# A change to a kernel

A Trainium2 kernel in raw Bass. Each change is traced through the code before it is run; then its result is given, and at the end why.

## The inputs

The reference program's inputs, by name, type and shape:

~~~text
L0_attn_x: float32 [4, 512, 128]
L0_attn_Wq: float32 [128, 128]
L0_attn_Wk: float32 [8, 128]
L0_attn_Wv: float32 [8, 128]
L0_attn_Wf: float32 [128, 128]
L0_attn_bf: float32 [128]
L0_ffn_gate_kernel: float32 [128, 16]
L0_ffn_gate_bias: float32 [16]
L0_ffn_w_gate: float32 [16, 128, 64]
L0_ffn_w_up: float32 [16, 128, 64]
L0_ffn_w_down: float32 [16, 64, 128]
L0_ffn_sw_gate: float32 [128, 128]
L0_ffn_sw_up: float32 [128, 128]
L0_ffn_sw_down: float32 [128, 128]
~~~

## The kernel

This version passes the check below. Parts that the changes do not touch are left out, as marked.

~~~python
from contextlib import ExitStack
import concourse.bass as bass
from concourse import mybir
ALU = mybir.AluOpType
ACT = mybir.ActivationFunctionType
AX = mybir.AxisListType
F32 = mybir.dt.float32
F32R = mybir.dt.float32r
P = 128
NB, SEQ, D = 4, 512, 128
NT = SEQ // P
E, M = 16, 64
CH = E * M // P + 1
NP2 = CH - 1
GROUPS, TOP_GROUPS, TOP_K, ROUTE_SCALE = 4, 2, 4, 2.5
HD, WINDOW = 8, 32
NH = D // HD
EPS = 1e-5
BR = P // 2 + 1
UNITS = 2 * NB
PICKED = -1e30
MASKED = -2.0 ** 100
G4 = 4
NG = NB * G4
B32, B64 = SEQ // 32, SEQ // 64
W32, W64 = 96, 128
PAD = 32
KROW = SEQ + 2 * PAD
PARTS = 3 * HD
KQ = 98
HID_LAG, DOWN_LAG = 3, 5
RING, CRING = 8, 8
PASS = NB * CH
SLOTS = PASS + DOWN_LAG
FFN1, ATTN, FFN2 = 0, 1, 2
def timeline():
    order = [(FFN1, s) for s in range(PASS)]
    late = [(FFN1, s) for s in range(PASS, SLOTS)]
    for t in range(NG + 3):
        order.append((ATTN, t))
        order += late[2 * t:2 * t + 2]
    order += [(FFN2, 0), (ATTN, NG + 3)]
    order += [(FFN2, s) for s in range(1, SLOTS)]
    return order
TIMELINE = timeline()
X_STATS = {(FFN1, 0): 1, (FFN1, 7): 2, (FFN1, 16): 3, (ATTN, 9): 4, (ATTN, 14): 5, (FFN2, 7): 6, (FFN2, 16): 7}
X_NORM = {(FFN1, 2): 1, (FFN1, 9): 2, (FFN1, 18): 3, (ATTN, 11): 4, (ATTN, 16): 5, (FFN2, 9): 6, (FFN2, 18): 7}
X_COLUMNS = {(FFN1, 3): 1, (FFN1, 10): 2, (FFN1, 19): 3, (ATTN, 12): 4, (FFN2, 1): 5, (FFN2, 10): 6, (FFN2, 19): 7}
LOGITS = {(FFN1, 4): 1, (FFN1, 11): 2, (FFN1, 20): 3, (ATTN, 13): 4, (FFN2, 2): 5, (FFN2, 11): 6, (FFN2, 20): 7}
ROUTE_STEPS = 21
ROUTE = {(FFN1, 0): (0, 0, 6), (FFN1, 1): (0, 6, 12), (FFN1, 2): (0, 12, 17), (FFN1, 3): (0, 17, 21),
         (FFN1, 5): (1, 0, 6), (FFN1, 6): (1, 6, 12), (FFN1, 7): (1, 12, 17), (FFN1, 8): (1, 17, 21),
         (ATTN, 14): (4, 0, 7), (ATTN, 15): (4, 7, 14), (ATTN, 16): (4, 14, 21)}
for _kind, _first in ((FFN1, 2), (FFN2, 5)):
    for _r in range(_first, _first + 2 + (_kind == FFN2)):
        _s = 3 + CH * (_r - _first) + (CH if _kind == FFN1 else 0)
        for _i, (_a, _b) in enumerate(((0, 4), (4, 8), (8, 12), (12, 16), (16, 21))):
            ROUTE[(_kind, _s + _i)] = (_r, _a, _b)
COMB = {(FFN1, 4): 0, (FFN1, 9): 1, (FFN1, 17): 2, (FFN1, 26): 3, (ATTN, 17): 4, (FFN2, 8): 5, (FFN2, 17): 6,
        (FFN2, 26): 7}
Y_COPY = {(FFN1, 15): 0, (FFN1, 24): 1, (FFN1, 33): 2, (ATTN, 3): 3, (FFN2, 15): 4, (FFN2, 24): 5, (FFN2, 33): 6}
Y_ROWS = {(FFN1, 16): 0, (FFN1, 25): 1, (FFN1, 34): 2, (ATTN, 3): 3, (FFN2, 16): 4, (FFN2, 25): 5, (FFN2, 34): 6}
XA_STATS = {(FFN1, 19): 0, (FFN1, 30): 1, (ATTN, 1): 2, (ATTN, 5): 3}
XA_NORM = {(FFN1, 20): 0, (FFN1, 31): 1, (ATTN, 2): 2, (ATTN, 6): 3}
XA_COLUMNS = {(FFN1, 22): 0, (ATTN, 0): 1, (ATTN, 4): 2, (ATTN, 8): 3}
Q_PROJ = {(FFN1, 24): 0, (ATTN, 1): 1, (ATTN, 5): 2, (ATTN, 9): 3}
KV_PROJ = {(FFN1, 25): 0, (ATTN, 1): 1, (ATTN, 5): 2, (ATTN, 9): 3}
V_ROWS = {(FFN1, 27): 0, (ATTN, 2): 1, (ATTN, 6): 2, (ATTN, 10): 3}
Q_SPREAD = {(FFN1, 32): (0, 0), (FFN1, 34): (0, 1), (ATTN, 3): (1, 0), (ATTN, 4): (1, 1), (ATTN, 7): (2, 0),
            (ATTN, 8): (2, 1), (ATTN, 11): (3, 0), (ATTN, 12): (3, 1)}
PROJECT = {(ATTN, 7): 0, (ATTN, 11): 1, (ATTN, 15): 2, (ATTN, 19): 3}
def hids(n):
    return sum(1 for m in range(n + 1) if m % CH < NP2)
FIRST_DELAY = (3, 2, 2, 1, 1)
def chunks(kind, s, lag):
    if kind == ATTN:
        return []
    first = PASS if kind == FFN2 else 0
    def slot(n):
        return n - first + lag + (FIRST_DELAY[n] if lag and n < len(FIRST_DELAY) else 0)
    return [n for n in range(first, first + PASS) if slot(n) == s]
def windows(row, start, count, step, width):
    return bass.AP(tensor=row.tensor, offset=row.offset + start, ap=[list(row.ap[0]), [step, count], [1, width]])
def macaron(nc, x, wg, wu, wd, gk, gbias, wq, wkv, wf, bias_in, ones_in, ident_in, tri_in, mask32_in, qrows_in,
            krows_in, out):
    ctx = ExitStack()
    with ctx:
        def sb(name, shape, dt=F32):
            return ctx.enter_context(nc.sbuf_tensor(name, shape, dt))
        def ps(name, shape):
            return ctx.enter_context(nc.psum_tensor(name, shape, F32))
        def sem(name):
            return ctx.enter_context(nc.semaphore(name))
        X = sb("X", [P, NB, NT, D])
# ... lines 95 to 101 left out
        wkv_hi, wkv_lo = sb("wkv_hi", [P, P], F32R), sb("wkv_lo", [P, P], F32R)
        wf_sb = sb("wf_sb", [P, 2, D])
        bias_raw, bias_parts = sb("bias_raw", [BR, D]), sb("bias_parts", [BR, D], F32R)
        ones_raw, ones_rows = sb("ones_raw", [BR, P]), sb("ones_rows", [BR, P], F32R)
        ident = sb("ident", [P, P])
        tri = sb("tri", [P, GROUPS, GROUPS])
        half, eps, minus = sb("half", [P, NT]), sb("eps", [P, NT]), sb("minus", [P, NT])
        zeros = sb("zeros", [2 * PARTS, 2 * PAD])
        stats, mv = sb("stats", [P, NT, 6]), sb("mv", [P, NT, 2])
        var_eps, rstd = sb("var_eps", [P, NT]), sb("rstd", [P, NT])
        minus_mean, shift = sb("minus_mean", [P, NT]), sb("shift", [P, NT])
        xn = sb("xn", [P, NT, D])
        xt_hi, xt_lo = sb("xt_hi", [P, 2, SEQ], F32R), sb("xt_lo", [P, 2, SEQ], F32R)
        r_exp, r_logit_lo, r_logit = sb("r_exp", [P, NT, E]), sb("r_logit_lo", [P, NT, E]), sb("r_logit", [P, NT, E])
        r_den, r_score, r_choice = sb("r_den", [P, NT, E]), sb("r_score", [P, NT, E]), sb("r_choice", [P, NT, E])
        r_pair = sb("r_pair", [P, NT * GROUPS, 6])
        r_group = sb("r_group", [P, NT, GROUPS])
# ... lines 119 to 128 left out
        c_all = sb("c_all", [P, CRING, SEQ])
        ring = sb("ring", [P, RING, SEQ])
        y_sb = sb("y_sb", [P, SEQ])
        astats, amv = sb("astats", [P, NT, 6]), sb("amv", [P, NT, 2])
        avar_eps, arstd = sb("avar_eps", [P, NT]), sb("arstd", [P, NT])
# ... lines 134 to 155 left out
        pG, pU = ps("pG", [P, 2, SEQ]), ps("pU", [P, 2, SEQ])
        pY = ps("pY", [P, 2, SEQ])
        p0, p1 = ps("p0", [P, SEQ]), ps("p1", [P, SEQ])
        comb_dram = nc.dram_tensor("comb_dram", (2, E, SEQ), F32, kind="Internal").ap()
        q_dram = nc.dram_tensor("q_dram", (2, NH, PARTS, SEQ), F32, kind="Internal").ap()
        k_dram = nc.dram_tensor("k_dram", (2, PARTS, KROW), F32, kind="Internal").ap()
        mask32_dram = nc.dram_tensor("mask32_dram", (32, 3, W32), F32, kind="Internal").ap()
        qrows_dram = nc.dram_tensor("qrows_dram", (KQ - 2 - PARTS, 64), F32, kind="Internal").ap()
        krows_dram = nc.dram_tensor("krows_dram", (KQ - PARTS, 3, W64), F32, kind="Internal").ap()
        eye32_dram = nc.dram_tensor("eye32_dram", (32, 32), F32, kind="Internal").ap()
        x_in = [sem(f"x_in{b}") for b in range(NB)]
        wg_in, wu_in, wd_in = ([sem(f"{w}_in{i}") for i in range(3)] for w in ("wg", "wu", "wd"))
        ident_in_done, gk_in, route_in, attn_w_in, out_done = (
            sem(n) for n in ("ident_in_done", "gk_in", "route_in", "attn_w_in", "out_done"))
        rows_moved, rows_in, pads_in = sem("rows_moved"), sem("rows_in"), sem("pads_in")
        zeroed, diag_zeroed, pads_zeroed, v_zeroed = (
            sem(n) for n in ("zeroed", "diag_zeroed", "pads_zeroed", "v_zeroed"))
        gk_hi_done, gk_lo_done = sem("gk_hi_done"), sem("gk_lo_done")
        w_hi_done, w_lo_dve, w_lo_pool = sem("w_hi_done"), sem("w_lo_dve"), sem("w_lo_pool")
        wq_scaled_done, attn_hi_done, attn_lo_done = sem("wq_scaled_done"), sem("attn_hi_done"), sem("attn_lo_done")
        bias_hi_done, bias_lo_done = sem("bias_hi_done"), sem("bias_lo_done")
        stats_done, mv_done, eps_done, rstd_done, minus_done, shift_done, xn_done = (
            sem(n) for n in ("stats_done", "mv_done", "eps_done", "rstd_done", "minus_done", "shift_done", "xn_done"))
        xt_psum, xt_hi_done, xt_lo_done = sem("xt_psum"), sem("xt_hi_done"), sem("xt_lo_done")
        logits_psum, logits_lo_done, logits_done = sem("logits_psum"), sem("logits_lo_done"), sem("logits_done")
        gate_exp_done, route_step = sem("gate_exp_done"), sem("route_step")
        comb_psum, comb_t_done, comb_stored = sem("comb_psum"), sem("comb_t_done"), sem("comb_stored")
        c_in = [sem(f"c_in{e}") for e in range(CRING)]
        g_psum, u_psum, silu_done, gu_done = sem("g_psum"), sem("u_psum"), sem("silu_done"), sem("gu_done")
        hid_done, down_done = sem("hid_done"), sem("down_done")
        y_copied, y_back, x_added = sem("y_copied"), sem("y_back"), sem("x_added")
        astats_done, amv_done, aeps_done, arstd_done, acentred_done, axn_done = (
            sem(n) for n in ("astats_done", "amv_done", "aeps_done", "arstd_done", "acentred_done", "axn_done"))
        xa_psum, xa_hi_done, xa_lo_done = sem("xa_psum"), sem("xa_hi_done"), sem("xa_lo_done")
        q_psum, q_hi_done, q_lo_done = sem("q_psum"), sem("q_hi_done"), sem("q_lo_done")
# ... lines 191 to 204 left out
        def wait(eng, s, n):
            if n > 0:
                eng.wait_ge(s, n)
        def third(w, i):
            return w[:, i * 3 * P:(i + 1) * 3 * P]
        block = ctx.enter_context(nc.Block())
        @block.sync
        def _(sp):
# ... lines 213 to 226 left out
            def combine_weights(r):
                sp.wait_ge(comb_t_done, r + 1)
                sp.dma_start(comb_dram[r % 2], comb_t[:]).then_inc(comb_stored, 16)
                sp.wait_ge(comb_stored, 16 * (r + 1))
                for e in range(NP2):
                    if r > 0:
                        sp.wait_ge(hid_done, hids(CH * (r - 1) + e))
                    sp.dma_start(c_all[:, e], comb_dram[r % 2, 2 * e:2 * e + 2].unsqueeze(0)
                                 .to_broadcast([M, 2, SEQ])).then_inc(c_in[e], 16)
            def store_q(a):
                dst = q_dram[a % 2]
                if a >= 2:
                    for g in (G4 * a - 6, G4 * a - 5):
                        sp.wait_ge(q_t_in[g % 2], 16 * (g // 2 + 1))
                sp.wait_ge(q_hi_done, a + 1)
                sp.dma_start(dst[:, 0:HD], q_hi[:].bitcast(F32)).then_inc(q_stored, 16)
                sp.dma_start(dst[:, HD:2 * HD], q_hi[:].bitcast(F32)).then_inc(q_stored, 16)
                sp.wait_ge(q_lo_done, a + 1)
                sp.dma_start(dst[:, 2 * HD:3 * HD], q_lo[:].bitcast(F32)).then_inc(q_stored, 16)
            def store_k(a):
                dst = k_dram[a % 2, :, PAD:PAD + SEQ]
                if a >= 2:
                    sp.wait_ge(k_t_in[G4 - 1], 16 * (a - 1))
                sp.wait_ge(k_hi_done, a + 1)
                sp.dma_start(dst[0:HD], k_hi[:].bitcast(F32)).then_inc(k_stored, 16)
                sp.dma_start(dst[2 * HD:3 * HD], k_hi[:].bitcast(F32)).then_inc(k_stored, 16)
                sp.wait_ge(k_lo_done, a + 1)
                sp.dma_start(dst[HD:2 * HD], k_lo[:].bitcast(F32)).then_inc(k_stored, 16)
            def load_k_diag(a, h):
                sp.wait_ge(k_stored, 48 * (a + 1))
                if a > 0:
                    sp.wait_ge(s_psum, 2 * (G4 * (a - 1) + 2 * h + 2))
                for j in range(4):
                    sp.dma_start(k_diag[PARTS * j:PARTS * (j + 1), h, :, j, :].bitcast(F32),
                                 windows(k_dram[a % 2], 32 * h * B32 // 2, B32 // 2, 32, W32))\
                        .then_inc(k_diag_in[h], 16)
            def load_q_stage(a):
                sp.wait_ge(q_stored, 48 * (a + 1))
                wait(sp, q_rep_done, 2 * a)
                rows = q_dram[a % 2].rearrange("(c j) r t -> j r c t", j=4)
                for j in range(4):
                    sp.dma_start(q_stage[PARTS * j:PARTS * (j + 1)].bitcast(F32), rows[j]).then_inc(q_stage_in, 16)
            def load_q_t(n):
                a, g = divmod(n, G4)
                sp.wait_ge(q_stored, 48 * (a + 1))
                if n > 1:
                    sp.wait_ge(st_psum, 4 * (n - 1))
                sp.dma_start(q_t[0:PARTS, n % 2].bitcast(F32), q_dram[a % 2].rearrange("h r t -> r h t")
                             [:, :, P * g:P * (g + 1)]).then_inc(q_t_in[n % 2], 16)
            def load_k_t(a, g):
                sp.wait_ge(k_stored, 48 * (a + 1))
                if a > 0:
                    sp.wait_ge(st_psum, 4 * (G4 * (a - 1) + g + 1))
                sp.dma_start(k_t[0:PARTS, 2 * g:2 * g + 2].bitcast(F32),
                             windows(k_dram[a % 2], P * g, 2, 64, W64)).then_inc(k_t_in[g], 16)
            def store_out(b):
                sp.wait_ge(x_added, NB + b + 1)
                sp.dma_start(out_t[b], X[:, b]).then_inc(out_done, 16)
# ... lines 285 to 297 left out
            sp.wait_ge(rows_moved, 4 * 16)
            sp.wait_ge(pads_zeroed, 1)
            k_all = k_dram.rearrange("u r t -> (u r) t")
            sp.dma_start(windows(k_all, 0, 2, PAD + SEQ, PAD), zeros[:].rearrange("p (s k) -> p s k", s=2))\
# ... lines 302 to 308 left out
            combine_weights(2)
            sp.wait_ge(diag_zeroed, 1)
            sp.dma_start(q_rep[4 * PARTS:P].bitcast(F32).rearrange("p h b c q -> p (h b c) q"),
                         eye32_dram.unsqueeze(1).to_broadcast([32, 4 * B32, 32])).then_inc(rows_in, 16)
# ... lines 313 to 363 left out
                tiles = slice(h * NT // 2, (h + 1) * NT // 2)
                sp.dma_start(out_t[NB - 1][:, tiles], X[:, NB - 1, tiles]).then_inc(out_done, 16)
            sp.wait_ge(out_done, 16 * (NB + 1))
        @block.gpsimd
        def _(pool):
            pool.memset(half[:], -0.5).then_inc(zeroed, 1)
            pool.memset(eps[:], EPS).then_inc(zeroed, 1)
            pool.memset(minus[:], -1.0).then_inc(zeroed, 1)
            pool.memset(r_masked[:], PICKED).then_inc(zeroed, 1)
            pool.memset(comb[:], 0.0).then_inc(zeroed, 1)
            def rstd_of(r):
                pool.wait_ge(mv_done, NT * (r + 1))
                pool.tensor_tensor(var_eps[:], mv[:, :, 1], eps[:], ALU.add).then_inc(eps_done, 1)
                wait(pool, xn_done, NT * r)
                pool.tensor_tensor(minus_mean[:], mv[:, :, 0], minus[:], ALU.mult).then_inc(minus_done, 1)
                pool.wait_ge(eps_done, r + 1)
                pool.tensor_tensor(rstd[:], var_eps[:], half[:], ALU.pow).then_inc(rstd_done, 1)
                pool.wait_ge(rstd_done, r + 1)
                pool.wait_ge(minus_done, r + 1)
                pool.tensor_tensor(shift[:], minus_mean[:], rstd[:], ALU.mult).then_inc(shift_done, 1)
            def normalize_attention(a):
                pool.wait_ge(amv_done, NT * (a + 1))
                pool.tensor_tensor(avar_eps[:], amv[:, :, 1], eps[:], ALU.add).then_inc(aeps_done, 1)
                wait(pool, xa_psum, a)
                pool.tensor_tensor(axn[:], X[:, a], amv[:, :, 0:1].to_broadcast([P, NT, D]), ALU.subtract)\
                    .then_inc(acentred_done, 1)
                pool.wait_ge(aeps_done, a + 1)
                pool.tensor_tensor(arstd[:], avar_eps[:], half[:], ALU.pow).then_inc(arstd_done, 1)
                pool.wait_ge(arstd_done, a + 1)
                pool.wait_ge(acentred_done, a + 1)
                pool.tensor_tensor(axn[:], axn[:], arstd[:].unsqueeze(2).to_broadcast([P, NT, D]), ALU.mult)\
                    .then_inc(axn_done, 1)
            def hid(n):
                pool.wait_ge(gu_done, n + 1)
                pool.wait_ge(c_in[n % CH], 16 * (n // CH + 1))
                pool.tensor_tensor(ring[:, n % RING], ring[:, n % RING], c_all[:, n % CH], ALU.mult)\
                    .then_inc(hid_done, 1)
            def max_rows(n):
                pool.wait_ge(m_t_done, n + 1)
                wait(pool, st_psum, 4 * (n - 1))
                for part in range(2):
                    pool.dma_start(q_t[KQ - 2 + part:KQ - 1 + part, n % 2].bitcast(F32)
                                   .rearrange("p h t -> p (h t)").rearrange("p (r q) -> p r q", q=32),
                                   max_t[part:P:2, n % 2]).then_inc(m_in[n % 2], 16)
            def spread_q(a, h):
                pool.wait_ge(q_stage_in, 64 * (a + 1))
                if a > 0:
                    pool.wait_ge(s_psum, 2 * (G4 * (a - 1) + 2 * h + 2))
                pool.tensor_copy(q_rep[0:4 * PARTS, h].rearrange("p b c q -> p c b q"),
                                 q_stage[:, :, SEQ // 2 * h:SEQ // 2 * (h + 1)].bitcast(F32)
                                 .rearrange("p c (b q) -> p c b q", q=32)).then_inc(q_rep_done, 1)
            pool.wait_ge(zeroed, 5)
            rstd_of(0)
            pool.memset(zeros[:], 0.0).then_inc(pads_zeroed, 1)
            pool.memset(k_diag[:].bitcast(F32), 0.0).then_inc(diag_zeroed, 1)
            pool.memset(v_one[:], 0.0).then_inc(zeroed, 1)
            pool.wait_ge(zeroed, 6)
            pool.memset(v_one[:, :, :, HD:HD + 1], 1.0).then_inc(zeroed, 1)
            for i in (1, 2):
                pool.wait_ge(w_hi_done, 2 * i + 1)
                pool.tensor_tensor(third(wg_lo, i), third(wg_raw, i), third(wg_hi, i).bitcast(F32), ALU.subtract)\
                    .then_inc(w_lo_pool, 1)
            for slot in TIMELINE:
                kind, t = slot
                if slot in X_STATS:
                    rstd_of(X_STATS[slot])
                for n in chunks(kind, t, HID_LAG):
                    if n % CH < NP2:
                        hid(n)
                if slot in XA_NORM:
                    normalize_attention(XA_NORM[slot])
                if kind == ATTN and 1 <= t <= NG:
# ... lines 436 to 439 left out
        def _(act):
            def normalize(r):
                act.wait_ge(shift_done, r + 1)
                wait(act, xt_psum, r)
                for t in range(NT):
                    act.activation(xn[:, t], X[:, r % NB, t], ACT.Identity, bias=shift[:, t:t + 1],
                                   scale=rstd[:, t:t + 1]).then_inc(xn_done, 1)
            def columns_hi(r):
                act.wait_ge(xt_psum, r + 1)
                wait(act, u_psum, CH * (r - 1))
                act.activation(xt_hi[:, r % 2], p0[:], ACT.Copy).then_inc(xt_hi_done, 1)
            def logits_lo(r):
                act.wait_ge(logits_psum, r + 1)
                act.activation(r_logit_lo[:], p0[:, 0:NT * 2 * E].rearrange("p (t h e) -> p t h e", t=NT, h=2)
                               [:, :, 1, :], ACT.Copy).then_inc(logits_lo_done, 1)
            def gate_exp(r):
                act.wait_ge(logits_done, r + 1)
                act.activation(r_exp[:], r_logit[:], ACT.Exp, scale=-1.0).then_inc(gate_exp_done, 1)
            def combine_columns(r):
                act.wait_ge(comb_psum, r + 1)
                wait(act, comb_stored, 16 * r)
                act.activation(comb_t[:], p1[0:E, :], ACT.Copy).then_inc(comb_t_done, 1)
            def silu(n):
                act.wait_ge(g_psum, n + 1)
                wait(act, down_done, n - RING + 1)
                act.activation(ring[:, n % RING], pG[:, n % 2], ACT.Silu).then_inc(silu_done, 1)
            def copy_y(u):
                act.wait_ge(down_done, CH * (u + 1))
                wait(act, y_back, u)
                act.activation(y_sb[:], pY[:, u % 2], ACT.Copy).then_inc(y_copied, 1)
            def attention_weights():
                act.wait_ge(attn_w_in, 5 * 16)
                act.mul(wq_scaled, wq_raw, float(HD) ** -0.5).then_inc(wq_scaled_done, 1)
                act.activation(wkv_hi[:], wkv_raw, ACT.Copy).then_inc(attn_hi_done, 1)
                act.activation(bias_parts[:], bias_raw[:], ACT.Copy).then_inc(bias_hi_done, 1)
                act.activation(ones_rows[:], ones_raw[:], ACT.Copy).then_inc(bias_hi_done, 1)
                act.wait_ge(wq_scaled_done, 1)
                act.activation(wq_hi[:], wq_scaled, ACT.Copy).then_inc(attn_hi_done, 1)
            def attention_columns(a):
                act.wait_ge(xa_psum, a + 1)
                wait(act, kv_psum, a)
                act.activation(xa_hi[:], p0[:], ACT.Copy).then_inc(xa_hi_done, 1)
            def q_high(a):
                act.wait_ge(q_psum, a + 1)
                wait(act, q_stored, 48 * a)
                act.activation(q_hi[:], p0[:], ACT.Copy).then_inc(q_hi_done, 1)
            def kv_high(a):
                act.wait_ge(kv_psum, a + 1)
                wait(act, k_stored, 48 * a)
                act.activation(k_hi[:], p0[0:HD, :], ACT.Copy).then_inc(k_hi_done, 1)
                wait(act, v_psum, a)
                act.activation(v_cols[32:64, PAD:PAD + SEQ], p0[32:64, :], ACT.Copy).then_inc(v_cols_done, 1)
            def exps(n, i):
                act.wait_ge(st_psum, 4 * n + i + 1)
                wait(act, pv_psum, n - 1)
                act.activation(probs[:, n % 2, i], pU[:, i % 2], ACT.Exp).then_inc(exp_done, 1)
            def copy_o(n):
                act.wait_ge(pv_psum, n + 1)
                wait(act, back_psum, n)
                act.activation(o_raw[:], pY[:, 0], ACT.Copy).then_inc(o_copied, 1)
            def output_columns(n):
                act.wait_ge(ot_psum, n + 1)
                wait(act, attn_psum, n // G4)
                act.activation(o_t[:, n % G4], p1[:, 0:P], ACT.Copy).then_inc(ot_copied, 1)
# ... lines 504 to 507 left out
            def weights_hi(i):
                act.wait_ge(wg_in[i], 16)
                act.activation(third(wg_hi, i), third(wg_raw, i), ACT.Copy).then_inc(w_hi_done, 1)
                act.wait_ge(wu_in[i], 16)
                act.activation(third(wu_hi, i), third(wu_raw, i), ACT.Copy).then_inc(w_hi_done, 1)
# ... lines 513 to 518 left out
            for slot in TIMELINE:
# ... lines 520 to 549 left out
                if slot in COMB:
                    combine_columns(COMB[slot])
            for h in range(2):
                cols = slice(h * SEQ // 2, (h + 1) * SEQ // 2)
                act.wait_ge(down_done, CH * UNITS)
                act.wait_ge(y_back, UNITS - 1)
                act.activation(y_sb[:, cols], pY[:, (UNITS - 1) % 2, cols], ACT.Copy).then_inc(y_copied, 1)
        @block.vector
        def _(dve):
            def layernorm(r):
                if r < NB:
                    dve.wait_ge(x_in[r], 16)
                else:
                    dve.wait_ge(attn_added, r - NB + 1)
                for t in range(NT):
                    dve.bn_stats(stats[:, t], X[:, r % NB, t]).then_inc(stats_done, 1)
                dve.wait_ge(stats_done, NT * (r + 1))
                wait(dve, shift_done, r)
                for t in range(NT):
                    dve.bn_aggr(mv[:, t], stats[:, t]).then_inc(mv_done, 1)
            def attention_layernorm(a):
                dve.wait_ge(x_added, a + 1)
                for t in range(NT):
                    dve.bn_stats(astats[:, t], X[:, a, t]).then_inc(astats_done, 1)
                dve.wait_ge(astats_done, NT * (a + 1))
                wait(dve, axn_done, a)
                for t in range(NT):
                    dve.bn_aggr(amv[:, t], astats[:, t]).then_inc(amv_done, 1)
            def columns_lo(r):
                dve.wait_ge(xt_hi_done, r + 1)
                dve.tensor_tensor(xt_lo[:, r % 2], p0[:], xt_hi[:, r % 2].bitcast(F32), ALU.subtract)\
                    .then_inc(xt_lo_done, 1)
            def sum_logits(r):
                dve.wait_ge(logits_lo_done, r + 1)
                dve.tensor_tensor(r_logit[:], p0[:, 0:NT * 2 * E].rearrange("p (t h e) -> p t h e", t=NT, h=2)
                                  [:, :, 0, :], r_logit_lo[:], ALU.add).then_inc(logits_done, 1)
            def route(run, k):
                if k == 1:
# ... lines 588 to 594 left out
                if k == 1:
                    ins = dve.tensor_scalar(r_den[:], r_exp[:], 1.0, None, ALU.add)
                elif k == 2:
                    ins = dve.reciprocal(r_score[:], r_den[:])
# ... lines 599 to 648 left out
            def gu(n):
                dve.wait_ge(silu_done, n + 1)
                dve.wait_ge(u_psum, n + 1)
                dve.tensor_tensor(ring[:, n % RING], ring[:, n % RING], pU[:, n % 2], ALU.mult).then_inc(gu_done, 1)
            def add_ffn(u):
                dve.wait_ge(y_back, u + 1)
                slab = X[:, u % NB].rearrange("p t d -> p (t d)")
                dve.scalar_tensor_tensor(slab, p1[:], 0.5, slab, ALU.mult, ALU.add).then_inc(x_added, 1)
            def attention_weights_lo():
                dve.wait_ge(attn_hi_done, 1)
                dve.tensor_tensor(wkv_lo[:], wkv_raw, wkv_hi[:].bitcast(F32), ALU.subtract).then_inc(attn_lo_done, 1)
                dve.wait_ge(attn_hi_done, 2)
                dve.tensor_tensor(wq_lo[:], wq_scaled, wq_hi[:].bitcast(F32), ALU.subtract).then_inc(attn_lo_done, 1)
                dve.wait_ge(bias_hi_done, 1)
                dve.tensor_tensor(bias_parts[BR - 1:BR, :], bias_raw[BR - 1:BR, :],
                                  bias_parts[BR - 1:BR, :].bitcast(F32), ALU.subtract).then_inc(bias_lo_done, 1)
            def attention_columns_lo(a):
                dve.wait_ge(xa_hi_done, a + 1)
                dve.tensor_tensor(xa_lo[:], p0[:], xa_hi[:].bitcast(F32), ALU.subtract).then_inc(xa_lo_done, 1)
            def q_low(a):
                dve.wait_ge(q_hi_done, a + 1)
                dve.tensor_tensor(q_lo[:], p0[:], q_hi[:].bitcast(F32), ALU.subtract).then_inc(q_lo_done, 1)
            def k_low(a):
                dve.wait_ge(v_cols_done, a + 1)
                dve.tensor_tensor(k_lo[:], p0[0:HD, :], k_hi[:].bitcast(F32), ALU.subtract).then_inc(k_lo_done, 1)
            def v_rows(a):
                dve.wait_ge(v_psum, a + 1)
                wait(dve, pv_psum, G4 * (a - 1))
                dve.tensor_copy(v_one[:, a % 2, :, 0:HD], p0[:, 0:B64 * 32].rearrange("p (i d) -> p i d", d=32)
                                [:, :, 0:HD]).then_inc(v_done, 1)
            def negated_max(n, h):
                dve.wait_ge(s_psum, 2 * n + h + 1)
                wait(dve, m_lo_done, n)
                dve.tensor_reduce(neg_max[:, :, 2 * h:2 * h + 2].rearrange("p j b -> p b j"),
                                  pG[:, :, 0:4 * W32].rearrange("p b (j k) -> p b j k", j=4), AX.X, ALU.max,
                                  negate=True).then_inc(max_done, 1)
            def max_columns(n):
                dve.wait_ge(max_done, 2 * n + 2)
                wait(dve, m_t_done, n)
                dve.tensor_copy(max_parts[:, :, :, 0].bitcast(F32R), neg_max[:]).then_inc(m_hi_done, 1)
                dve.wait_ge(m_hi_done, n + 1)
                dve.tensor_tensor(max_parts[:, :, :, 1], neg_max[:], max_parts[:, :, :, 0], ALU.subtract)\
                    .then_inc(m_lo_done, 1)
                dve.wait_ge(m_lo_done, n + 1)
                wait(dve, m_in[n % 2], 32 * (n // 2))
                dve.transpose(max_t[:, n % 2], max_parts[:].rearrange("p j b h -> p (j b h)")).then_inc(m_t_done, 1)
            def output_rows(n):
                back = pY[:, 1].rearrange("p (s r) -> p s r", r=32)
                dve.wait_ge(back_psum, n + 1)
                dve.reciprocal(o_inv[:], back[:, :, HD]).then_inc(o_inv_done, 1)
                dve.wait_ge(o_inv_done, n + 1)
                wait(dve, ot_psum, n)
                dve.tensor_tensor(o_norm[:], back[:, :, 0:HD], o_inv[:].unsqueeze(2).to_broadcast([P, 16, HD]),
                                  ALU.mult).then_inc(o_norm_done, 1)
            def add_attention(a):
                slab = X[:, a].rearrange("p t d -> p (t d)")
                dve.wait_ge(attn_psum, a + 1)
                dve.tensor_tensor(slab, p0[:], slab, ALU.add).then_inc(attn_added, 1)
            dve.memset(v_cols[32:64, 0:PAD], 0.0).then_inc(v_zeroed, 1)
            dve.memset(v_cols[32:64, PAD + SEQ:KROW], 0.0).then_inc(v_zeroed, 1)
            layernorm(0)
            dve.wait_ge(gk_hi_done, 1)
            dve.tensor_tensor(gk_parts[:, 1], gk_raw[:], gk_parts[:, 0].bitcast(F32), ALU.subtract)\
                .then_inc(gk_lo_done, 1)
            dve.wait_ge(w_hi_done, 1)
            dve.tensor_tensor(third(wg_lo, 0), third(wg_raw, 0), third(wg_hi, 0).bitcast(F32), ALU.subtract)\
                .then_inc(w_lo_dve, 1)
            columns_lo(0)
            dve.wait_ge(w_hi_done, 2)
            dve.tensor_tensor(third(wu_lo, 0), third(wu_raw, 0), third(wu_hi, 0).bitcast(F32), ALU.subtract)\
                .then_inc(w_lo_dve, 1)
            sum_logits(0)
            dve.wait_ge(zeroed, 5)
            dve.wait_ge(route_in, 32)
            for slot in TIMELINE:
                kind, t = slot
                if slot in ROUTE:
                    r, lo, hi = ROUTE[slot]
                    for k in range(lo + 1, hi + 1):
                        route(r, k)
                for n in chunks(kind, t, 0):
                    gu(n)
                if kind == FFN1 and t in (0, 1):
                    dve.wait_ge(w_hi_done, 4 + 2 * t)
                    dve.tensor_tensor(third(wu_lo, t + 1), third(wu_raw, t + 1), third(wu_hi, t + 1).bitcast(F32),
                                      ALU.subtract).then_inc(w_lo_dve, 1)
                if kind == ATTN and t < NG:
                    negated_max(t, 0)
                if slot in X_STATS:
                    layernorm(X_STATS[slot])
                if slot in X_COLUMNS:
                    columns_lo(X_COLUMNS[slot])
                if slot in LOGITS:
                    sum_logits(LOGITS[slot])
                if slot == (FFN1, 18):
                    attention_weights_lo()
                if slot in XA_STATS:
# ... lines 746 to 754 left out
                if kind == ATTN and t < NG:
                    negated_max(t, 1)
                    max_columns(t)
                if slot in KV_PROJ:
                    k_low(KV_PROJ[slot])
                if slot == (FFN1, 27):
                    dve.wait_ge(zeroed, 7)
                if slot in V_ROWS:
                    v_rows(V_ROWS[slot])
                if slot in PROJECT:
                    add_attention(PROJECT[slot])
            for h in range(2):
                tiles = X[:, NB - 1, h * NT // 2:(h + 1) * NT // 2].rearrange("p t d -> p (t d)")
                dve.wait_ge(y_back, UNITS + h)
                dve.scalar_tensor_tensor(tiles, (p0, p1)[h][:, 0:SEQ // 2], 0.5, tiles, ALU.mult, ALU.add)\
                    .then_inc(x_added, 1)
        @block.tensor
        def _(pe):
            def three(dst, w_hi, w_lo, x_hi, x_lo):
                pe.matmul(dst, w_hi, x_hi, start=True, stop=False)
                pe.matmul(dst, w_lo, x_hi, start=False, stop=False)
                return pe.matmul(dst, w_hi, x_lo, start=False, stop=True)
            def columns(r):
                pe.wait_ge(xn_done, NT * (r + 1))
                if r == 4:
                    pe.wait_ge(attn_added, 2)
                elif r == 5:
                    pe.wait_ge(attn_added, 4)
                else:
                    wait(pe, logits_done, r)
                for t in range(NT):
                    ins = pe.transpose(p0[:, P * t:P * (t + 1)], xn[:, t], ident[:])
                ins.then_inc(xt_psum, 1)
            def logits(r):
                pe.wait_ge(xt_hi_done, r + 1)
                pe.wait_ge(xt_lo_done, r + 1)
                for t in range(NT):
                    tok = slice(P * t, P * (t + 1))
                    dst = p0[:, 2 * E * t:2 * E * (t + 1)]
                    parts = gk_parts[:].rearrange("p h e -> p (h e)")
                    pe.matmul(dst, xt_hi[:, r % 2, tok], parts, start=True, stop=False)
                    ins = pe.matmul(dst, xt_lo[:, r % 2, tok], parts, start=False, stop=True)
                ins.then_inc(logits_psum, 1)
# ... lines 798 to 825 left out
            def up(n):
                u, e = divmod(n, CH)
                if n in (0, 3, 6):
                    pe.wait_ge(w_lo_dve, 2 + n // 3)
                if n == PASS:
                    pe.wait_ge(exp_done, 4 * NG)
                wait(pe, gu_done, n - 1)
                cols = slice(P * e, P * (e + 1))
                three(pU[:, n % 2], wu_hi[:, cols], wu_lo[:, cols], xt_hi[:, u % 2], xt_lo[:, u % 2])\
                    .then_inc(u_psum, 1)
# ... lines 836 to 851 left out
            def y_to_rows(u):
                pe.wait_ge(y_copied, u + 1)
                if u == 3:
                    pe.wait_ge(x_added, 3)
                else:
                    pe.wait_ge(comb_t_done, u + 2)
                for t in range(NT):
                    cols = slice(P * t, P * (t + 1))
                    ins = pe.transpose(p1[:, cols], y_sb[:, cols], ident[:])
                ins.then_inc(y_back, 1)
            def attention_to_columns(a):
                pe.wait_ge(axn_done, a + 1)
                if a == 0:
                    pe.wait_ge(logits_done, NB)
                elif a < 3:
                    pe.wait_ge(v_done, a)
                else:
                    pe.wait_ge(attn_added, 1)
                for t in range(NT):
                    ins = pe.transpose(p0[:, P * t:P * (t + 1)], axn[:, t], ident[:])
                ins.then_inc(xa_psum, 1)
            def q_proj(a):
                if a == 0:
                    pe.wait_ge(attn_lo_done, 2)
                pe.wait_ge(xa_hi_done, a + 1)
                pe.wait_ge(xa_lo_done, a + 1)
                three(p0[:], wq_hi[:], wq_lo[:], xa_hi[:], xa_lo[:]).then_inc(q_psum, 1)
            def kv_proj(a):
                pe.wait_ge(q_lo_done, a + 1)
                three(p0[:], wkv_hi[:], wkv_lo[:], xa_hi[:], xa_lo[:]).then_inc(kv_psum, 1)
            def v_to_rows(a):
                if a == 0:
                    pe.wait_ge(v_zeroed, 2)
                pe.wait_ge(v_cols_done, a + 1)
                pe.wait_ge(k_lo_done, a + 1)
                for i in range(B64):
                    ins = pe.transpose(p0[:, 32 * i:32 * (i + 1)], v_cols[32:64, 64 * i:64 * i + W64],
                                       ident[32:64, 32:64])
                ins.then_inc(v_psum, 1)
# ... lines 891 to 905 left out
            def key_scores(n, i):
                a, g = divmod(n, G4)
                b, heads = divmod(i, 2)
                if i == 0:
                    pe.wait_ge(q_t_in[n % 2], 16 * (n // 2 + 1))
                    pe.wait_ge(k_t_in[g], 16 * (a + 1))
                    pe.wait_ge(m_in[n % 2], 32 * (n // 2 + 1))
                if n == 0 and i == 0:
                    pe.wait_ge(gu_done, PASS)
                wait(pe, exp_done, 4 * n + i - 1)
                pe.matmul(pU[:, i % 2], k_t[:, 2 * g + b], q_t[:, n % 2, 8 * heads:8 * heads + 8, 64 * b:64 * (b + 1)],
                          start=True, stop=True).then_inc(st_psum, 1)
            def weighted_values(n):
                a, g = divmod(n, G4)
# ... lines 920 to 931 left out
            def output_to_rows(n):
                pe.wait_ge(o_copied, n + 1)
                wait(pe, o_norm_done, n)
                if n == 0:
                    pe.wait_ge(y_copied, 4)
                for c in range(4):
                    ins = pe.transpose(pY[:, 1, P * c:P * (c + 1)], o_raw[:, P * c:P * (c + 1)], ident[:])
                ins.then_inc(back_psum, 1)
            def output_to_columns(n):
                pe.wait_ge(o_norm_done, n + 1)
                if n == 0:
                    pe.wait_ge(x_added, 4)
                elif n == 14:
                    pe.wait_ge(comb_t_done, 5)
                else:
                    pe.wait_ge(ot_copied, n)
                pe.transpose(p1[:, 0:P], o_norm[:].rearrange("p s d -> p (s d)"), ident[:]).then_inc(ot_psum, 1)
            def project(a):
# ... lines 950 to 960 left out
                pe.matmul(p0[:].rearrange("p (t d) -> p t d", d=D), ones_rows[:],
                          bias_parts[:].unsqueeze(1).to_broadcast([BR, NT, D]), start=True, stop=False)
                for g in range(G4):
                    for i in range(2):
                        for b in range(2):
                            rows = slice(64 * b, 64 * (b + 1))
                            ins = pe.matmul(p0[rows, P * g:P * (g + 1)], o_t[rows, g, 64 * i:64 * (i + 1)],
                                            wf_sb[rows, i], start=False, stop=g == G4 - 1 and i == 1)
                ins.then_inc(attn_psum, 1)
            pe.wait_ge(ident_in_done, 16)
            columns(0)
            pe.wait_ge(gk_lo_done, 1)
            logits(0)
            for slot in TIMELINE:
                kind, t = slot
                for n in chunks(kind, t, 0):
                    gate(n)
                    up(n)
                if kind == ATTN and t < NG:
                    scores(t, 0)
                if slot in X_COLUMNS:
                    columns(X_COLUMNS[slot])
                if slot in LOGITS:
                    logits(LOGITS[slot])
                if slot in Y_ROWS:
                    y_to_rows(Y_ROWS[slot])
                if slot in COMB and kind != ATTN:
                    combine_to_columns(COMB[slot])
                if slot in XA_COLUMNS:
                    attention_to_columns(XA_COLUMNS[slot])
# ... lines 991 to 1024 left out
def kernel(**inputs):
# ... lines 1026 to 1028 left out
    def a(name):
        return np.asarray(inputs[name])
    def put(z):
        return np.ascontiguousarray(z)
# ... lines 1033 to 1043 left out
    def band(queries, width, first_key, limit):
        q = np.arange(queries)[:, None]
        k = np.arange(width)[None, :] - WINDOW
        ok = (np.abs(q - k) <= WINDOW) & (k >= first_key) & (k < limit)
        return np.where(ok, 0.0, MASKED).astype(np.float32)
# ... lines 1049 to 1066 left out
    args = [nc.dram_tensor(n, z.shape, mybir.dt.from_np(z.dtype), kind="ExternalInput").ap()
            for n, z in arrays.items()]
    out = nc.dram_tensor("out", (NB * SEQ, D), F32, kind="ExternalOutput").ap()
# ... lines 1070 to 1073 left out
~~~

## The check

Each version is built for the chip and then run in the instruction-level simulator with its race detector on. The run must end, and the outputs must be finite and agree with the reference within bounds. A version can fail by a data race, a semaphore race, a deadlock, NaN or inf, wrong values, a read of memory that it has not written, or a refusal by the build. The simulator fills memory that was never written with NaN and refuses most reads of bytes that still belong to an earlier tile.

## Change 1, to the kernel above

~~~diff
--- before.py
+++ after.py
@@ -43,20 +43,20 @@
     order += [(FFN2, s) for s in range(1, SLOTS)]
     return order
 TIMELINE = timeline()
-X_STATS = {(FFN1, 0): 1, (FFN1, 7): 2, (FFN1, 16): 3, (ATTN, 9): 4, (ATTN, 14): 5, (FFN2, 7): 6, (FFN2, 16): 7}
-X_NORM = {(FFN1, 2): 1, (FFN1, 9): 2, (FFN1, 18): 3, (ATTN, 11): 4, (ATTN, 16): 5, (FFN2, 9): 6, (FFN2, 18): 7}
-X_COLUMNS = {(FFN1, 3): 1, (FFN1, 10): 2, (FFN1, 19): 3, (ATTN, 12): 4, (FFN2, 1): 5, (FFN2, 10): 6, (FFN2, 19): 7}
-LOGITS = {(FFN1, 4): 1, (FFN1, 11): 2, (FFN1, 20): 3, (ATTN, 13): 4, (FFN2, 2): 5, (FFN2, 11): 6, (FFN2, 20): 7}
+X_STATS = {(FFN1, 1): 1, (FFN1, 7): 2, (FFN1, 16): 3, (ATTN, 9): 4, (ATTN, 14): 5, (FFN2, 7): 6, (FFN2, 16): 7}
+X_SHIFT = {(FFN1, 2): 1, (FFN1, 8): 2, (FFN1, 17): 3, (ATTN, 10): 4, (ATTN, 15): 5, (FFN2, 8): 6, (FFN2, 17): 7}
+X_NORM = {(FFN1, 3): 1, (FFN1, 9): 2, (FFN1, 18): 3, (ATTN, 11): 4, (ATTN, 16): 5, (FFN2, 9): 6, (FFN2, 18): 7}
+X_COLUMNS = {(FFN1, 4): 1, (FFN1, 10): 2, (FFN1, 19): 3, (ATTN, 12): 4, (FFN2, 1): 5, (FFN2, 10): 6, (FFN2, 19): 7}
+LOGITS = {(FFN1, 5): 1, (FFN1, 11): 2, (FFN1, 20): 3, (ATTN, 13): 4, (FFN2, 2): 5, (FFN2, 11): 6, (FFN2, 20): 7}
 ROUTE_STEPS = 21
-ROUTE = {(FFN1, 0): (0, 0, 6), (FFN1, 1): (0, 6, 12), (FFN1, 2): (0, 12, 17), (FFN1, 3): (0, 17, 21),
-         (FFN1, 5): (1, 0, 6), (FFN1, 6): (1, 6, 12), (FFN1, 7): (1, 12, 17), (FFN1, 8): (1, 17, 21),
+ROUTE = {(FFN1, 0): (0, 0, 21), (FFN1, 6): (1, 0, 8), (FFN1, 7): (1, 8, 15), (FFN1, 8): (1, 15, 21),
          (ATTN, 14): (4, 0, 7), (ATTN, 15): (4, 7, 14), (ATTN, 16): (4, 14, 21)}
 for _kind, _first in ((FFN1, 2), (FFN2, 5)):
     for _r in range(_first, _first + 2 + (_kind == FFN2)):
         _s = 3 + CH * (_r - _first) + (CH if _kind == FFN1 else 0)
         for _i, (_a, _b) in enumerate(((0, 4), (4, 8), (8, 12), (12, 16), (16, 21))):
             ROUTE[(_kind, _s + _i)] = (_r, _a, _b)
-COMB = {(FFN1, 4): 0, (FFN1, 9): 1, (FFN1, 17): 2, (FFN1, 26): 3, (ATTN, 17): 4, (FFN2, 8): 5, (FFN2, 17): 6,
+COMB = {(FFN1, 3): 0, (FFN1, 9): 1, (FFN1, 17): 2, (FFN1, 26): 3, (ATTN, 17): 4, (FFN2, 8): 5, (FFN2, 17): 6,
         (FFN2, 26): 7}
 Y_COPY = {(FFN1, 15): 0, (FFN1, 24): 1, (FFN1, 33): 2, (ATTN, 3): 3, (FFN2, 15): 4, (FFN2, 24): 5, (FFN2, 33): 6}
 Y_ROWS = {(FFN1, 16): 0, (FFN1, 25): 1, (FFN1, 34): 2, (ATTN, 3): 3, (FFN2, 16): 4, (FFN2, 25): 5, (FFN2, 34): 6}
@@ -105,11 +105,10 @@
         ones_raw, ones_rows = sb("ones_raw", [BR, P]), sb("ones_rows", [BR, P], F32R)
         ident = sb("ident", [P, P])
         tri = sb("tri", [P, GROUPS, GROUPS])
-        half, eps, minus = sb("half", [P, NT]), sb("eps", [P, NT]), sb("minus", [P, NT])
+        half = sb("half", [P, NT])
         zeros = sb("zeros", [2 * PARTS, 2 * PAD])
         stats, mv = sb("stats", [P, NT, 6]), sb("mv", [P, NT, 2])
-        var_eps, rstd = sb("var_eps", [P, NT]), sb("rstd", [P, NT])
-        minus_mean, shift = sb("minus_mean", [P, NT]), sb("shift", [P, NT])
+        var_eps, rstd, shift = sb("var_eps", [P, NT]), sb("rstd", [P, NT]), sb("shift", [P, NT])
         xn = sb("xn", [P, NT, D])
         xt_hi, xt_lo = sb("xt_hi", [P, 2, SEQ], F32R), sb("xt_lo", [P, 2, SEQ], F32R)
         r_exp, r_logit_lo, r_logit = sb("r_exp", [P, NT, E]), sb("r_logit_lo", [P, NT, E]), sb("r_logit", [P, NT, E])
@@ -168,14 +167,14 @@
         ident_in_done, gk_in, route_in, attn_w_in, out_done = (
             sem(n) for n in ("ident_in_done", "gk_in", "route_in", "attn_w_in", "out_done"))
         rows_moved, rows_in, pads_in = sem("rows_moved"), sem("rows_in"), sem("pads_in")
-        zeroed, diag_zeroed, pads_zeroed, v_zeroed = (
-            sem(n) for n in ("zeroed", "diag_zeroed", "pads_zeroed", "v_zeroed"))
+        zeroed, diag_zeroed, pads_zeroed, v_zeroed, warm = (
+            sem(n) for n in ("zeroed", "diag_zeroed", "pads_zeroed", "v_zeroed", "warm"))
         gk_hi_done, gk_lo_done = sem("gk_hi_done"), sem("gk_lo_done")
         w_hi_done, w_lo_dve, w_lo_pool = sem("w_hi_done"), sem("w_lo_dve"), sem("w_lo_pool")
         wq_scaled_done, attn_hi_done, attn_lo_done = sem("wq_scaled_done"), sem("attn_hi_done"), sem("attn_lo_done")
         bias_hi_done, bias_lo_done = sem("bias_hi_done"), sem("bias_lo_done")
-        stats_done, mv_done, eps_done, rstd_done, minus_done, shift_done, xn_done = (
-            sem(n) for n in ("stats_done", "mv_done", "eps_done", "rstd_done", "minus_done", "shift_done", "xn_done"))
+        stats_done, mv_done, eps_done, rstd_done, shift_done, xn_done = (
+            sem(n) for n in ("stats_done", "mv_done", "eps_done", "rstd_done", "shift_done", "xn_done"))
         xt_psum, xt_hi_done, xt_lo_done = sem("xt_psum"), sem("xt_hi_done"), sem("xt_lo_done")
         logits_psum, logits_lo_done, logits_done = sem("logits_psum"), sem("logits_lo_done"), sem("logits_done")
         gate_exp_done, route_step = sem("gate_exp_done"), sem("route_step")
@@ -367,29 +366,18 @@
         @block.gpsimd
         def _(pool):
             pool.memset(half[:], -0.5).then_inc(zeroed, 1)
-            pool.memset(eps[:], EPS).then_inc(zeroed, 1)
-            pool.memset(minus[:], -1.0).then_inc(zeroed, 1)
             pool.memset(r_masked[:], PICKED).then_inc(zeroed, 1)
             pool.memset(comb[:], 0.0).then_inc(zeroed, 1)
             def rstd_of(r):
-                pool.wait_ge(mv_done, NT * (r + 1))
-                pool.tensor_tensor(var_eps[:], mv[:, :, 1], eps[:], ALU.add).then_inc(eps_done, 1)
+                pool.wait_ge(eps_done, r + 1)
                 wait(pool, xn_done, NT * r)
-                pool.tensor_tensor(minus_mean[:], mv[:, :, 0], minus[:], ALU.mult).then_inc(minus_done, 1)
-                pool.wait_ge(eps_done, r + 1)
                 pool.tensor_tensor(rstd[:], var_eps[:], half[:], ALU.pow).then_inc(rstd_done, 1)
-                pool.wait_ge(rstd_done, r + 1)
-                pool.wait_ge(minus_done, r + 1)
-                pool.tensor_tensor(shift[:], minus_mean[:], rstd[:], ALU.mult).then_inc(shift_done, 1)
             def normalize_attention(a):
-                pool.wait_ge(amv_done, NT * (a + 1))
-                pool.tensor_tensor(avar_eps[:], amv[:, :, 1], eps[:], ALU.add).then_inc(aeps_done, 1)
+                pool.wait_ge(aeps_done, a + 1)
+                pool.tensor_tensor(arstd[:], avar_eps[:], half[:], ALU.pow).then_inc(arstd_done, 1)
                 wait(pool, xa_psum, a)
                 pool.tensor_tensor(axn[:], X[:, a], amv[:, :, 0:1].to_broadcast([P, NT, D]), ALU.subtract)\
                     .then_inc(acentred_done, 1)
-                pool.wait_ge(aeps_done, a + 1)
-                pool.tensor_tensor(arstd[:], avar_eps[:], half[:], ALU.pow).then_inc(arstd_done, 1)
-                pool.wait_ge(arstd_done, a + 1)
                 pool.wait_ge(acentred_done, a + 1)
                 pool.tensor_tensor(axn[:], axn[:], arstd[:].unsqueeze(2).to_broadcast([P, NT, D]), ALU.mult)\
                     .then_inc(axn_done, 1)
@@ -412,12 +400,10 @@
                 pool.tensor_copy(q_rep[0:4 * PARTS, h].rearrange("p b c q -> p c b q"),
                                  q_stage[:, :, SEQ // 2 * h:SEQ // 2 * (h + 1)].bitcast(F32)
                                  .rearrange("p c (b q) -> p c b q", q=32)).then_inc(q_rep_done, 1)
-            pool.wait_ge(zeroed, 5)
-            rstd_of(0)
             pool.memset(zeros[:], 0.0).then_inc(pads_zeroed, 1)
             pool.memset(k_diag[:].bitcast(F32), 0.0).then_inc(diag_zeroed, 1)
             pool.memset(v_one[:], 0.0).then_inc(zeroed, 1)
-            pool.wait_ge(zeroed, 6)
+            pool.wait_ge(zeroed, 4)
             pool.memset(v_one[:, :, :, HD:HD + 1], 1.0).then_inc(zeroed, 1)
             for i in (1, 2):
                 pool.wait_ge(w_hi_done, 2 * i + 1)
@@ -425,8 +411,6 @@
                     .then_inc(w_lo_pool, 1)
             for slot in TIMELINE:
                 kind, t = slot
-                if slot in X_STATS:
-                    rstd_of(X_STATS[slot])
                 for n in chunks(kind, t, HID_LAG):
                     if n % CH < NP2:
                         hid(n)
@@ -567,6 +551,13 @@
                 wait(dve, shift_done, r)
                 for t in range(NT):
                     dve.bn_aggr(mv[:, t], stats[:, t]).then_inc(mv_done, 1)
+                dve.wait_ge(mv_done, NT * (r + 1))
+                wait(dve, rstd_done, r)
+                dve.tensor_scalar(var_eps[:], mv[:, :, 1], EPS, None, ALU.add).then_inc(eps_done, 1)
+            def shift_of(r):
+                dve.wait_ge(rstd_done, r + 1)
+                dve.scalar_tensor_tensor(shift[:], mv[:, :, 0], -1.0, rstd[:], ALU.mult, ALU.mult)\
+                    .then_inc(shift_done, 1)
             def attention_layernorm(a):
                 dve.wait_ge(x_added, a + 1)
                 for t in range(NT):
@@ -575,6 +566,8 @@
                 wait(dve, axn_done, a)
                 for t in range(NT):
                     dve.bn_aggr(amv[:, t], astats[:, t]).then_inc(amv_done, 1)
+                dve.wait_ge(amv_done, NT * (a + 1))
+                dve.tensor_scalar(avar_eps[:], amv[:, :, 1], EPS, None, ALU.add).then_inc(aeps_done, 1)
             def columns_lo(r):
                 dve.wait_ge(xt_hi_done, r + 1)
                 dve.tensor_tensor(xt_lo[:, r % 2], p0[:], xt_hi[:, r % 2].bitcast(F32), ALU.subtract)\
@@ -704,9 +697,11 @@
                 slab = X[:, a].rearrange("p t d -> p (t d)")
                 dve.wait_ge(attn_psum, a + 1)
                 dve.tensor_tensor(slab, p0[:], slab, ALU.add).then_inc(attn_added, 1)
+            dve.memset(ring[:, 0], 0.0).then_inc(warm, 1)
             dve.memset(v_cols[32:64, 0:PAD], 0.0).then_inc(v_zeroed, 1)
             dve.memset(v_cols[32:64, PAD + SEQ:KROW], 0.0).then_inc(v_zeroed, 1)
             layernorm(0)
+            shift_of(0)
             dve.wait_ge(gk_hi_done, 1)
             dve.tensor_tensor(gk_parts[:, 1], gk_raw[:], gk_parts[:, 0].bitcast(F32), ALU.subtract)\
                 .then_inc(gk_lo_done, 1)
@@ -718,7 +713,7 @@
             dve.tensor_tensor(third(wu_lo, 0), third(wu_raw, 0), third(wu_hi, 0).bitcast(F32), ALU.subtract)\
                 .then_inc(w_lo_dve, 1)
             sum_logits(0)
-            dve.wait_ge(zeroed, 5)
+            dve.wait_ge(zeroed, 3)
             dve.wait_ge(route_in, 32)
             for slot in TIMELINE:
                 kind, t = slot
@@ -736,6 +731,8 @@
                     negated_max(t, 0)
                 if slot in X_STATS:
                     layernorm(X_STATS[slot])
+                if slot in X_SHIFT:
+                    shift_of(X_SHIFT[slot])
                 if slot in X_COLUMNS:
                     columns_lo(X_COLUMNS[slot])
                 if slot in LOGITS:
@@ -758,7 +755,7 @@
                 if slot in KV_PROJ:
                     k_low(KV_PROJ[slot])
                 if slot == (FFN1, 27):
-                    dve.wait_ge(zeroed, 7)
+                    dve.wait_ge(zeroed, 5)
                 if slot in V_ROWS:
                     v_rows(V_ROWS[slot])
                 if slot in PROJECT:
@@ -967,6 +964,9 @@
                             ins = pe.matmul(p0[rows, P * g:P * (g + 1)], o_t[rows, g, 64 * i:64 * (i + 1)],
                                             wf_sb[rows, i], start=False, stop=g == G4 - 1 and i == 1)
                 ins.then_inc(attn_psum, 1)
+            pe.wait_ge(warm, 1)
+            for _ in range(6):
+                pe.matmul(pY[:, 1], ring[:, 0, 0:P], ring[:, 0], start=True, stop=True)
             pe.wait_ge(ident_in_done, 16)
             columns(0)
             pe.wait_ge(gk_lo_done, 1)
~~~

### Trace

1. The diff, hunk by hunk.
 - Tables: `X_STATS`, `X_NORM`, `X_COLUMNS`, `LOGITS` move r=1 one slot later. `X_SHIFT` is new. `ROUTE` puts run 0 wholly in (FFN1,0) and run 1 in slots 6 to 8. `COMB` moves run 0 to (FFN1,3).
 - Buffers: `eps`, `minus`, `minus_mean` go; `half`, `var_eps`, `rstd`, `shift` stay.
 - Semaphores: `warm` is added and `minus_done` removed.
 - Pool setup: two memsets go, so `zeroed` counts fewer. `rstd_of` shrinks to one pow, and `normalize_attention` loses its eps add.
 - Pool start: `pool.wait_ge(zeroed, 5)` and `rstd_of(0)` go, and `wait_ge(zeroed, 6)` becomes 4.
 - Pool loop: `if slot in X_STATS: rstd_of(X_STATS[slot])` goes.
 - Vector: `layernorm` and `attention_layernorm` add EPS. `shift_of` is new. `memset(ring[:, 0], 0.0)` is new. `shift_of(0)` and the `X_SHIFT` call are new. The `zeroed` waits become 3 and 5.
 - Tensor: six warm matmuls into `pY[:, 1]` behind `warm`.

2. Are the new `zeroed` counts right? Pool increments in order: half 1, r_masked 2, comb 3, v_one 4, and after `wait_ge(zeroed, 4)` the ones column 5. Vector waits 3 before routing, which covers r_masked and comb, and 5 at (FFN1,27), which covers v_one. All increments come from one engine, whose queue the Trainium skill's PSUM page calls strict FIFO. The counts close.

3. Does `half` still have an ordered writer before a pow? The removed `wait_ge(zeroed, 5)` guarded it. Pool passes `wait_ge(zeroed, 4)` before its loop, and that value includes the first memset, so any pow in the loop follows it. This closes for `normalize_attention`, whose call in the loop is printed.

4. Warm matmuls: who writes `ring[:, 0]`? `dve.memset(ring[:, 0], 0.0).then_inc(warm, 1)` is Vector's first instruction, and Tensor waits `warm` 1. The operands are fp32 [128,128] and [128,512], and the output of 512 fp32 is one 2 KiB bank. The first later writer of ring slot 0 is `silu(0)`, behind `g_psum` 1, and `gate(0)` comes after the warm matmuls in Tensor's program; the skill's tensor engine page says matmuls complete in program order. The later users of `pY[:, 1]` come through `down`, whose lines are left out, also after them on Tensor. `start=True` on each of the six overwrites. Nothing wrong at this place.

5. New Vector operands. `tensor_scalar(var_eps[:], mv[:, :, 1], EPS, None, ALU.add)` takes a strided SBUF input [128,4] and an immediate. `scalar_tensor_tensor(shift[:], mv[:, :, 0], -1.0, rstd[:], ...)` takes two SBUF inputs which both start at partition 0, so the quadrant hazard does not arise. Same-engine reads after writes: the add follows `wait_ge(mv_done, NT*(r+1))`, which is 4 for r=0. `shift_of` reads mv after that wait. These are legal.

6. Do the handshakes across iterations hold on paper? For r=0 `wait(dve, rstd_done, 0)` is empty. For r=1 `layernorm(1)` at (FFN1,1) waits `shift_done` 1 before rewriting mv and `rstd_done` 1 before rewriting var_eps. `shift_of(1)` at (FFN1,2) waits `rstd_done` 2. For the last run, r=7, `shift_of(7)` at (FFN2,17) waits `rstd_done` 8. So the scheme needs eight increments of `rstd_done`, one per run.

7. Who supplies them? The only instruction with `.then_inc(rstd_done, 1)` is the pow inside pool's `rstd_of`. Its two call sites in the passing code were `rstd_of(0)` before the memsets of `zeros`, and `if slot in X_STATS: rstd_of(X_STATS[slot])` in pool's loop. The diff removes both and adds none: after the change the pool loop begins `kind, t = slot` and goes straight to `for n in chunks(kind, t, HID_LAG):`. Is a call hidden in the left-out lines 436 to 439? The hunk headers account for every change: -425 to +411 with two lines gone gives an offset of -16, and the next hunk is -567 to +551, again -16. So those four lines are unchanged. A call already there would have been in the passing code as an additional call per run, beside the two it shows. They also stand in pool's loop, after `if kind == ATTN and 1 <= t <= NG:`. `rstd_of` is local to the pool function, so no other engine can call it.

8. Following r=0 on the machine. Vector does the three memsets, bn_stats, bn_aggr and the add, so `eps_done` is 1. Then `shift_of(0)` runs `dve.wait_ge(rstd_done, r + 1)`, that is, 1. `rstd_done` is 0. Pool meanwhile finishes its memsets, subtracts the `wg_lo` thirds once `w_hi_done` allows, and reaches `hid(0)`, whose `wait_ge(gu_done, 1)` needs Vector's `gu(0)`. Vector is stopped before its loop.

9. The others follow. Scalar's `normalize(0)` waits `shift_done` 1, which only `shift_of` increments. Tensor's `columns(0)` waits `xn_done` 4, which only `normalize` increments, so `gate(0)` is never issued. The sync queue's `combine_weights` waits `comb_t_done`, also unreached. No engine holding one of these waits can release another, because the missing increment exists in no issued instruction.

10. Could an earlier fault come first? Before the stop run only loads, the memsets of pool and Vector, weight splits, the warm matmuls, and layernorm 0. Step 4 ordered the warm accesses. `v_cols` memsets are unchanged. The `zeros`, `k_diag` and `v_one` memsets only start sooner, being those buffers' first writes. Nothing there reads unwritten bytes, and the removed names `eps`, `minus` and `minus_mean` have no printed reader left: `rstd_of` and `normalize_attention`, their printed users, were rewritten.

11. Remaining tables, briefly. `logits` r=1 lands at slot 5, ahead of `ROUTE` run 1 at slot 6; run 0 follows `sum_logits(0)`. `combine_to_columns` is left out and nothing is concluded from it. None of these slots is reached.

12. Weighing: the missing producer of `rstd_done` is certain on every schedule and blocks Vector at its first `shift_of(0)`. The forecast is a hang, with `dve.wait_ge(rstd_done, 1)` as the stuck wait and Scalar, Tensor and pool waiting behind it.

Verdict before the run: it deadlocks (chance of passing: 3 in 100).

### Result

The version deadlocked.

~~~text
DeadlockException: Deadlock detected!
simulate(): machine quiescent with 33 timeline(s) still parked — deadlock:
  core 0 I-1481: parked on SemWait { wait: SyncWait { sync_type: semaphore, id: 139, ant_name: Some("rstd_done"), wait_mode: sem_ge_imm, wait_value: Some(1), wait_reg: None }, receive_overhead_ns: 7 }
  core 0 I-2672: parked on SemWait { wait: SyncWait { sync_type: semaphore, id: 141, ant_name: Some("xn_done"), wait_mode: sem_ge_imm, wait_value: Some(4), wait_reg: None }, receive_overhead_ns: 29 }
[cut]
~~~

## Trying a fix

Step 7 found this fault: `I-1481` is parked for `rstd_done` 1 as in step 8, and `I-2672` for `xn_done` 4 as in step 9. The repair must restore both Pool calls of `rstd_of`; the first needs a `zeroed` wait for `half`, now a count of 3.

~~~diff
--- before.py
+++ after.py
@@ -401,4 +401,6 @@
                                  q_stage[:, :, SEQ // 2 * h:SEQ // 2 * (h + 1)].bitcast(F32)
                                  .rearrange("p c (b q) -> p c b q", q=32)).then_inc(q_rep_done, 1)
+            pool.wait_ge(zeroed, 3)
+            rstd_of(0)
             pool.memset(zeros[:], 0.0).then_inc(pads_zeroed, 1)
             pool.memset(k_diag[:].bitcast(F32), 0.0).then_inc(diag_zeroed, 1)
@@ -412,4 +414,6 @@
             for slot in TIMELINE:
                 kind, t = slot
+                if slot in X_STATS:
+                    rstd_of(X_STATS[slot])
                 for n in chunks(kind, t, HID_LAG):
                     if n % CH < NP2:
~~~

Eight calls now give the eight `rstd_done` increments. Each Pool call waits on `eps_done` from Vector's `X_STATS` slot, and Vector asks for the result only in a later slot, so no cycle appears. The old power's readers are covered by `xn_done`. The remaining risk is what the hang hid: the moved slots against left-out lines, and `normalize_attention` reading `arstd` behind `acentred_done` alone, which in-order Pool completion should cover. The first fault should be gone. Chance of passing: 86 in 100.

The patched version passed the check.

The run confirms that the two calls cure the hang; the patched version was not run on a chip. Neither hunk was tested alone. Apart from the deletion of the two calls and of the `zeroed` wait before the first, no part of the change is given up. The forecast's "Each Pool call waits on `eps_done` from Vector's `X_STATS` slot" fails for run 0: `layernorm(0)` and `shift_of(0)` stand before Vector's loop, as `rstd_of(0)` does before Pool's. The other seven runs fit it.

## Why change 1 failed

The rule comes from the code: a wait passes only if some issued instruction makes its increment. In the passing kernel the two call sites of `rstd_of`, one before Pool's loop and one inside it, supplied it.

A chip would stop too (not run): the Trainium skill's page on debugging hangs lists unsatisfiable semaphore waits among the causes of a hang.

The trace in hindsight. The forecast was right. Step 7 decided it: it finds the producer, shows both calls deleted, and counts the hunk offsets (-14 at the start of the pool loop hunk, -16 after its two lines go, -16 at the next header) to show that the left-out lines hide no change. Steps 8 and 9 also give the two printed waits. Step 8 says more than the print shows where it takes Pool on to `hid(0)`: Pool first needs `w_hi_done` 3 and 5 from Scalar's `weights_hi`, and Scalar's calls before its loop are left out. If `normalize(0)` stands before those calls, Pool stops at `w_hi_done`. The hang is the same either way.

Step 4 says that the later users of `pY[:, 1]` come through `down`, but the printed `output_to_rows` writes it too; its transposes also follow the warm matmuls on Tensor. Step 1 leaves out that `normalize_attention` also drops `pool.wait_ge(arstd_done, a + 1)`, which the patched version does not restore.

Step 4 leaned in part on the left-out `gate` and `down`, and step 11 left `combine_to_columns` open. The patched version keeps the warm matmuls, the new operands and the moved tables, and passes, so the doubts about them close for the simulator only.

To carry over. When a change splits a helper's work between engines, look for a remaining call of each half on its own engine, and count the increments that those calls make against every wait on the semaphore.
